# Start-up path: early layer-norm statistics, first-batch row loads split by head pair, PE warm-up, and the reordering around them

A Trainium2 kernel in raw Bass, reviewed for correctness before it was run.

## The reference

~~~python
import numpy as np
import jax
import jax.numpy as jnp
def _softmax(x, axis=-1):
    return jax.nn.softmax(x, axis=axis)
def _gelu(x):
    return jax.nn.gelu(x, approximate=True)
def _silu(x):
    return jax.nn.silu(x)
def _sigmoid(x):
    return jax.nn.sigmoid(x)
def _layernorm(x, axis=-1, eps=1e-05):
    m = jnp.mean(x, axis=axis, keepdims=True)
    v = jnp.var(x, axis=axis, keepdims=True)
    return (x - m) / jnp.sqrt(v + eps)
def _scatter_add(tgt, idx, src, axis=0):
    return tgt.at[idx].add(src)
def _segment_sum(src, seg, n):
    return jax.ops.segment_sum(src, seg, n)
kernel_name = 'mk_seq_preln_d1_jaxref_r8_4bca52'
def setup_inputs(seed: int=0):
    np.random.seed(seed)
    _w = jnp.asarray
    def _L0_attn_setup():
        import jax, jax.numpy as jnp
        import numpy as np
        ROPE_BASE = 10000.0
        def _rope_tables(T, head_dim, dtype):
            inv_freq = 1.0 / ROPE_BASE ** (jnp.arange(0, head_dim, 2, dtype=jnp.float32) / head_dim)
            freqs = jnp.arange(T, dtype=jnp.float32)[:, None] * inv_freq[None, :]
            freqs = jnp.repeat(freqs, 2, axis=-1)
            return (jnp.cos(freqs).astype(dtype), jnp.sin(freqs).astype(dtype))
        def _rotate_half(x):
            x = x.reshape(x.shape[:-1] + (-1, 2))
            x1, x2 = (x[..., 0], x[..., 1])
            return jnp.stack((-x2, x1), axis=-1).reshape(x.shape[:-2] + (-1,))
        def _apply_rope(x, cos, sin):
            return x * cos[None, None] + _rotate_half(x) * sin[None, None]
        key = jax.random.key(seed)
        k1, k2, k3 = jax.random.split(key, 3)
        B, T, C = (4, 256, 128)
        x = jax.random.normal(k1, (B, T, C), dtype=jnp.float32)
        W_attn = jax.random.normal(k2, (C, 3 * C), dtype=jnp.float32) * 0.02
        W_proj = jax.random.normal(k3, (C, C), dtype=jnp.float32) * 0.02
        return {'x': x, 'W_attn': W_attn, 'W_proj': W_proj}
    _L0_attn_in = _L0_attn_setup()
    def _L0_ffn_setup():
        import jax, jax.numpy as jnp
        import numpy as np
        from jax.scipy.special import logsumexp
        EPS = 1e-06
        SINKHORN_ITERS = 8
        TEMPERATURE = 1.0
        def sinkhorn(logits):
            t = jnp.log(jnp.clip(logits, EPS)) / TEMPERATURE
            for _ in range(SINKHORN_ITERS):
                t = t - logsumexp(t, axis=-2, keepdims=True)
                t = t - logsumexp(t, axis=-1, keepdims=True)
            return jnp.exp(t)
        key = jax.random.key(seed)
        k1, k2, k3 = jax.random.split(key, 3)
        b, n, d, e, h = (4, 512, 128, 8, 1)
        x = jax.random.normal(k1, (b, n, d), dtype=jnp.float32)
        gate_w = jax.random.normal(k2, (h, d, e), dtype=jnp.float32)
        experts = jax.random.normal(k3, (e, d, d), dtype=jnp.float32) * 0.02
        return {'x': x, 'gate_w': gate_w, 'experts': experts}
    _L0_ffn_in = _L0_ffn_setup()
    _d = {'L0_attn_x': _L0_attn_in['x'], 'L0_attn_W_attn': _L0_attn_in['W_attn'], 'L0_attn_W_proj': _L0_attn_in['W_proj'], 'L0_ffn_gate_w': _L0_ffn_in['gate_w'], 'L0_ffn_experts': _L0_ffn_in['experts']}
    _x0 = _d['L0_attn_x']
    _d['L0_attn_x'] = jax.random.normal(jax.random.fold_in(jax.random.key(seed), 1), (8, 512, 128), dtype=_x0.dtype)
    del _x0
    return _d
def reference(L0_attn_x, L0_attn_W_attn, L0_attn_W_proj, L0_ffn_gate_w, L0_ffn_experts):
    def _L0_attn_ref(x, W_attn, W_proj):
        import jax, jax.numpy as jnp
        import numpy as np
        ROPE_BASE = 10000.0
        def _rope_tables(T, head_dim, dtype):
            inv_freq = 1.0 / ROPE_BASE ** (jnp.arange(0, head_dim, 2, dtype=jnp.float32) / head_dim)
            freqs = jnp.arange(T, dtype=jnp.float32)[:, None] * inv_freq[None, :]
            freqs = jnp.repeat(freqs, 2, axis=-1)
            return (jnp.cos(freqs).astype(dtype), jnp.sin(freqs).astype(dtype))
        def _rotate_half(x):
            x = x.reshape(x.shape[:-1] + (-1, 2))
            x1, x2 = (x[..., 0], x[..., 1])
            return jnp.stack((-x2, x1), axis=-1).reshape(x.shape[:-2] + (-1,))
        def _apply_rope(x, cos, sin):
            return x * cos[None, None] + _rotate_half(x) * sin[None, None]
        B, T, C = x.shape
        n_head = 16
        hd = C // n_head
        qkv = x @ W_attn
        q, k, v = jnp.split(qkv, 3, axis=-1)
        q = q.reshape(B, T, n_head, hd).transpose(0, 2, 1, 3)
        k = k.reshape(B, T, n_head, hd).transpose(0, 2, 1, 3)
        v = v.reshape(B, T, n_head, hd).transpose(0, 2, 1, 3)
        cos, sin = _rope_tables(T, hd, x.dtype)
        q = _apply_rope(q, cos, sin)
        k = _apply_rope(k, cos, sin)
        att = jnp.einsum('bhqd,bhkd->bhqk', q, k) * (1.0 / jnp.sqrt(jnp.array(hd, dtype=x.dtype)))
        causal = jnp.tril(jnp.ones((T, T), dtype=bool))
        att = jnp.where(causal[None, None], att, jnp.array(-jnp.inf, dtype=att.dtype))
        att = jax.nn.softmax(att, axis=-1)
        y = jnp.einsum('bhqk,bhkd->bhqd', att, v)
        y = y.transpose(0, 2, 1, 3).reshape(B, T, C)
        return y @ W_proj
    def _L0_ffn_ref(x, gate_w, experts):
        import jax, jax.numpy as jnp
        import numpy as np
        from jax.scipy.special import logsumexp
        EPS = 1e-06
        SINKHORN_ITERS = 8
        TEMPERATURE = 1.0
        def sinkhorn(logits):
            t = jnp.log(jnp.clip(logits, EPS)) / TEMPERATURE
            for _ in range(SINKHORN_ITERS):
                t = t - logsumexp(t, axis=-2, keepdims=True)
                t = t - logsumexp(t, axis=-1, keepdims=True)
            return jnp.exp(t)
        b, n, d = x.shape
        h, _, e = gate_w.shape
        m = n // e
        xh = x[:, None]
        gate_logits = jnp.einsum('bhnd,hde->bhne', xh, gate_w)
        gates = sinkhorn(gate_logits)
        g = jnp.swapaxes(gates, -1, -2)
        gv, idx = jax.lax.top_k(g, m)
        gate_values = jnp.swapaxes(gv, -1, -2)
        routed_indices = jnp.swapaxes(idx, -1, -2)
        hard_gates = (gate_values > 0.5).astype(x.dtype)
        bi = jnp.arange(b)[:, None, None, None]
        hi = jnp.arange(h)[None, :, None, None]
        routed = xh[bi, hi, routed_indices]
        experts4 = experts[:, None, :, :]
        out = jnp.einsum('bhmei,ehio->bhmeo', routed, experts4)
        out = out * hard_gates[..., None]
        y = jnp.zeros_like(xh).at[bi, hi, routed_indices].set(out)
        return y[:, 0]
    x = L0_attn_x
    x = x + _L0_attn_ref(_layernorm(x, axis=-1), L0_attn_W_attn, L0_attn_W_proj)
    x = x + _L0_ffn_ref(_layernorm(x, axis=-1), L0_ffn_gate_w, L0_ffn_experts)
    return x
_drawn_inputs = setup_inputs
def setup_inputs(seed=0):
    import zlib
    import numpy as np
    out = dict(_drawn_inputs(seed))
    spreads = {}
    factors = {'L0_attn_W_attn': 5.65, 'L0_attn_W_proj': 3.685}
    for name, (base, spread) in spreads.items():
        noise = np.random.default_rng([zlib.crc32(name.encode()), seed]).standard_normal(out[name].shape)
        drawn = base * np.exp(spread * noise) if base else spread * noise
        out[name] = jnp.asarray(drawn.astype(out[name].dtype))
    for name, factor in factors.items():
        out[name] = (out[name] * factor).astype(out[name].dtype)
    return out
~~~

## The kernel before

This version passed the check below.

Parts that the change does not touch are left out, as marked.

~~~python
import numpy as np
import concourse.bass as bass
from concourse import mybir
from contextlib import ExitStack
F32 = mybir.dt.float32
F16 = mybir.dt.float16
BF16 = mybir.dt.bfloat16
U32 = mybir.dt.uint32
ACT = mybir.ActivationFunctionType
ALU = mybir.AluOpType
AX = mybir.AxisListType
B, T, C = 8, 512, 128
H, HD = 16, 8
E = 8
P = 128
TB = T // P
PAIRS = H // 2
TOPK = T // E
SINKHORN_ITERS = 8
MID = B * E - 2
LN_EPS = 1e-5
CLIP_EPS = 1e-6
Q_PART = [0, 0, 0, 1, 1, 2]
K_PART = [1, 0, 2, 0, 1, 0]
SLOTS = [[slice(0, 3), slice(3, 5), slice(5, 6)], [slice(1, 6, 2), slice(0, 5, 4), slice(2, 3)]]
PRODUCTS = len(Q_PART)
HEAD_ROWS = len(Q_PART) * HD
ROWS_K = 2 * HEAD_ROWS
MAX_ROW = ROWS_K
ALL_K = MAX_ROW + 8
VS = HD + 1
VKB = H * VS + 32
STEP = [("w", 8), ("n", 0), ("n", 1), ("v", 0), ("u", 0), ("w", 9), ("x", 0), ("u", 1), ("u", 2),
        ("v", 3), ("u", 3), ("mx", 0), ("v", 1), ("v", 2), ("u", 4), ("c", 0), ("x", 1), ("u", 5),
        ("c", 1), ("u", 6), ("c", 2), ("x", 2), ("u", 7), ("c", 3), ("c", 4), ("c", 5), ("x", 3),
        ("ot", 0), ("c", 6), ("u", 8), ("c", 7), ("u", 9), ("x", 4)]
LAST_V = [i for kind, i in STEP if kind == "v"][-1]
EXTRAS = {(0, 1): "xnT n", (0, 2): "q n", (0, 3): "qs n", (0, 4): "k n", (1, 0): "ks n",
          (1, 1): "yT p", (1, 2): "proj p", (1, 3): "v n", (2, 4): "xn2T p", (3, 2): "logits p"}
ROTATE = {(0, "c", 4): 0, (1, "u", 2): 1}
CUT = {(1, "x", 0): (0, 0), (1, "v", 1): (1, 0), (1, "c", 1): (1, 1), (1, "u", 6): (0, 1),
       (1, "x", 3): (1, 2)}
CUT_V = {(1, "c", 4): (0, 2)}
PART_ORDER = [(0, 0), (1, 0), (1, 1), (0, 1), (1, 2), (0, 2)]
SUBTRACT = {(1, "u", 2): (1, 0), (1, "u", 3): (0, 0), (1, "c", 1): (0, 1), (1, "u", 6): (1, 1)}
NORMALIZE = (0, "w", 9)
# ... lines 47 to 49 left out
UNITS = [[(3, i, 0)] for i in range(4)] + [[(2, i, 0), (0, i, 3 * P)] for i in range(4)] + \
        [[(1, 2 * i, 0), (1, 2 * i + 1, 2 * P)] for i in range(2)]
NU = len(UNITS)
CHUNKS = [[(i, 0, 0)] for i in range(4)] + [[(i, 1, 0), (i, 3, 3 * P)] for i in range(4)] + \
         [[(2 * i, 2, 0), (2 * i + 1, 2, 2 * P)] for i in range(2)]
NC = len(CHUNKS)
AT = {(i, kb): (c, col) for c, parts in enumerate(CHUNKS) for i, kb, col in parts}
BANK = [0, 1, 2, 0, 1, 2, 0, 1, 2, 1]
BACK = [4, 2, 4, 3, 3, 3, 3, 3, 3, 2]
NZ = 8
ZEROED = {0: 2, 1: 6, 3: 6, 2: 8}
# ... lines 61 to 71 left out
MISC = _shared_bank_order()
MISC_START = ["xnT n"]
MISC_END = ["ot3 p", "yT p", "proj p", "xn2T p", "logits p"]
PREV = sum(m.endswith("p") for m in MISC)
NEXT = sum(m.endswith("n") for m in MISC)
DIRECT = 5
STORED = DIRECT * TB
SHARE = [[3], [3], [3], [2, 3], [2, 3]]
OTHERS = [[t for t in range(TB) if t not in own] for own in SHARE]
DENSE_END, DENSE_SINK = 3, SINKHORN_ITERS
# ... lines 82 to 101 left out
def build(nc, x_in, w_qkv, w_swap, w_proj, gate_w, experts, rope, tri, ident, small, out):
    ctx = ExitStack()
    with ctx:
        def sb(name, shape, dt=F32):
            return ctx.enter_context(nc.sbuf_tensor(name, shape, dt))
        def sem(name):
            return ctx.enter_context(nc.semaphore(name))
        YS = sb("YS", [P, 22 * E * C])
# ... lines 110 to 119 left out
        KZ = [[arena([P, PAIRS, T], BF16) for h in range(2)] for i in range(2)]
        QP = [arena([P, PAIRS, T], BF16) for i in range(2)]
        PT = [arena([P, NC, T]) for i in range(2)]
        assert STORED * E * C <= taken[0] <= 22 * E * C
        WQKV = sb("WQKV", [P, 3 * C])
        WSWAP = sb("WSWAP", [P, 2 * C])
        WPROJ = sb("WPROJ", [P, C])
        WGATE = sb("WGATE", [P, E])
        WEXP = sb("WEXP", [P, E, C])
        ROPE = sb("ROPE", [P, 4, T])
        TRI = sb("TRI", [P, T])
        IDF = sb("IDF", [P, P])
        IDB = sb("IDB", [P, P], BF16)
        SMALL = sb("SMALL", [P, T + 2 * B * E - 2 + E])
        RANKC = sb("RANKC", [P, 2 * B * E - 2], BF16)
        ONES = sb("ONES", [P, P])
        NHALF = sb("NHALF", [P, B * TB])
        ONER = sb("ONER", [2, PAIRS // 2, T], BF16)
        X = sb("X", [P, B * TB, C])
        LG = sb("LG", [P, B * TB, E])
        VP = [sb(f"VP{i}", [P, TB * VKB]) for i in range(2)]
        XN = sb("XN", [P, TB, C])
        XNT = sb("XNT", [P, T])
        ST = sb("ST", [P, B * TB, 6])
        MV = sb("MV", [P, B * TB, 2])
        RSTD = sb("RSTD", [P, B * TB])
        SHIFT = sb("SHIFT", [P, B * TB])
        TC = sb("TC", [P, T])
        TS = sb("TS", [P, T])
        RES = [sb(f"RES{w}", [P, T]) for w in range(2)]
        PARTS = [sb(f"PARTS{w}", [P, 3, T], BF16) for w in range(2)]
        MX = [sb(f"MX{i}", [P, 16]) for i in range(2)]
        NMX = sb("NMX", [P, 8, 2, 2], BF16)
        JUNK = [sb(f"JUNK{i}", [P, T], BF16) for i in range(3)]
        OT = sb("OT", [P, T])
        RSUM = sb("RSUM", [P, TB, 4])
        Y = sb("Y", [P, TB, C])
        YT = sb("YT", [P, T])
# ... lines 158 to 163 left out
        KT = sb("KT", [P, B, TB, E])
        PROD = sb("PROD", [P, 2, TB, B * E // 2])
        GATES = sb("GATES", [P, TB, B, E])
        SCALED = sb("SCALED", [P, B, TB, E])
        RINV = sb("RINV", [P, B * TB])
        RSC = sb("RSC", [P, B * TB])
        CSUM = sb("CSUM", [P, B, E])
        CSC = sb("CSC", [P, B, E])
        GT = [sb(f"GT{i}", [B * E, T]) for i in range(2)]
        TOPV = [sb(f"TOPV{i}", [B * E, 8]) for i in range(2)]
        TOPI = sb("TOPI", [B * E, TOPK], U32)
        TOPF = sb("TOPF", [B * E, 2, TOPK])
        IT = sb("IT", [P, B * E // 2])
        TOKEN = sb("TOKEN", [P, T], F16)
        OH = [sb(f"OH{i}", [P, T], BF16) for i in range(4)]
        RT = sb("RT", [B * E, T])
        KEY = sb("KEY", [P, TB * B, E])
        KMAX = sb("KMAX", [P, B * TB])
        HARD = sb("HARD", [P, B * TB, E])
        OPEN = sb("OPEN", [P, TB * B, E])
        W = sb("W", [P, TB * B * E])
        XS = [sb(f"XS{i}", [P, T]) for i in range(2)]
        WY = [YS[:, E * C * n:E * C * n + E * C].rearrange("p (e c) -> p e c", e=E)
# ... lines 187 to 190 left out
        CHB = ctx.enter_context(nc.psum_tensor("CHB", [P, 3 * T], F32))
        ROWB = ctx.enter_context(nc.psum_tensor("ROWB", [P, 3 * T], F32))
        CH = [CHB[:, T * i:T * i + T] for i in range(3)]
        ROWP = [ROWB[:, T * i:T * i + T] for i in range(3)]
        PVB = ctx.enter_context(nc.psum_tensor("PVB", [P, T], F32))
        MB = ctx.enter_context(nc.psum_tensor("MB", [P, T], F32))
        MBH = MB[:, :].bitcast(BF16)
        MB4 = MB[:, :].rearrange("p (a c) -> p a c", a=TB)
        SUMS = (MB, PVB)
        FIRSTB = ROWP + CH[0:2]
        EXPB = [CHB[:, 0:2 * T], ROWB[:, 0:2 * T]]
        DIRECTB = [(CH[0], CH[1]), (ROWP[0], ROWP[1]), (CH[2], PVB[:, :]), (ROWP[2], MB[:, :])]
        xn2_dram = nc.dram_tensor("xn2_scratch", [B, P, T], F32, kind="Internal").ap()
        scratch = nc.dram_tensor("parts_scratch", [2, 2, PRODUCTS, HD, 2, PAIRS, T], BF16, kind="Internal").ap()
        ident_loaded = sem("ident_loaded")
        x_first = sem("x_first_loaded")
        x_rest = sem("x_rest_loaded")
        weights = sem("weights_loaded")
        tables = sem("tables_loaded")
        later_weights = sem("later_weights_loaded")
        first_full = sem("first_projections")
        built = sem("constants_built")
        first_turned = sem("first_turned")
        one_rows = sem("one_rows_loaded")
        rows_ready = sem("score_rows_ready")
        row_max = sem("row_max_done")
# ... lines 217 to 224 left out
        misc_free = sem("misc_free")
        ln_stats = sem("ln_stats")
        ln_rstd = sem("ln_rstd")
        xn_ready = sem("xn_ready")
        ln2_stats = sem("ln2_stats")
        ln2_rstd = sem("ln2_rstd")
# ... lines 231 to 233 left out
        xn2_saved = sem("xn2_saved")
        stored = [sem("q_stored"), sem("k_stored")]
        loaded = [sem("q_loaded"), sem("k_loaded")]
        sink_prod = [sem(f"sinkhorn_product_{h}") for h in range(2)]
        sink_sum = [sem(f"sinkhorn_sum_{h}") for h in range(2)]
# ... lines 239 to 263 left out
        def batches(eng, one):
# ... lines 265 to 268 left out
            one(Batch(B - 1, 1, nxt=False))
        def store_part(queue, b, par, w, n):
            queue.wait_ge(part[w], 3 * b + n + 1)
            dst = scratch[w, par][SLOTS[w][n]].rearrange("s d h a t -> (d h a) s t")
            queue.dma_start(dst, PARTS[w][:, n:n + 1, :].to_broadcast([P, dst.shape[1], T])).then_inc(stored[w], 16)
        def load_rows(queue, b, par, w):
            queue.wait_ge(stored[w], 48 * b + 48)
            for h in range(2):
                rows = (QP[par] if w == 0 else KZ[par][h])[:, :, :].rearrange("p a t -> p (a t)")
                queue.dma_start(rows[HEAD_ROWS * h:HEAD_ROWS * h + HEAD_ROWS, :],
                                scratch[w, par, :, :, h].rearrange("s d a t -> (s d) (a t)")).then_inc(loaded[w], 16)
        @block.sync
        def _(sp):
            xv = x_in.rearrange("b (t p) c -> b p t c", p=P)
            Xv = [X[:, TB * b:TB * b + TB, :] for b in range(B)]
            sp.dma_start(Xv[0], xv[0]).then_inc(x_first, 16)
            sp.dma_start(IDF[:, :], ident).then_inc(ident_loaded, 16)
            sp.dma_start(WQKV[:, :], w_qkv).then_inc(weights, 16)
            sp.dma_start(WSWAP[:, :], w_swap).then_inc(weights, 16)
            sp.dma_start(ROPE[:, :, :], rope).then_inc(weights, 16)
            sp.dma_start(TRI[:, :], tri).then_inc(tables, 16)
            sp.dma_start(SMALL[:, :], small).then_inc(tables, 16)
            sp.dma_start(WPROJ[:, :], w_proj).then_inc(later_weights, 16)
            sp.dma_start(WGATE[:, :], gate_w).then_inc(later_weights, 16)
            for b in range(1, B):
                sp.dma_start(Xv[b], xv[b]).then_inc(x_rest, 16)
            sp.dma_start(WEXP[:, :, :], experts.rearrange("e d o -> d e o")).then_inc(later_weights, 16)
            sp.wait_ge(built, 8)
            for i in range(2):
                for h in range(2):
                    for j in range(2):
                        r = MAX_ROW + 4 * j + 2 * h
                        sp.dma_start(KZ[i][h][r:r + 2, j:PAIRS:2, :], ONER[:, :, :]).then_inc(one_rows, 16)
            for n in range(3):
                store_part(sp, 0, 0, 0, n)
            load_rows(sp, 0, 0, 0)
            def one(bt):
                if bt.nxt:
                    for w, n in PART_ORDER:
                        store_part(sp, bt.b + 1, 1 - bt.par, w, n)
                    if bt.prev:
                        sp.wait_ge(chunk_ready, 4 * NC * bt.b)
                    load_rows(sp, bt.b + 1, 1 - bt.par, 0)
                    load_rows(sp, bt.b + 1, 1 - bt.par, 1)
                if bt.prev:
                    save_xn2(bt)
# ... lines 315 to 330 left out
            for b in list(range(DIRECT, B)) + list(range(DIRECT)):
                if b >= DIRECT:
                    sp.wait_ge(chain, TB * E * (b - DIRECT + 1))
                else:
                    own, others = by_now(b)
                    own = min(own + own % 2, by_now(DIRECT - 1)[0])
# ... lines 337 to 340 left out
        @block.tensor
        def _(pe):
            def misc(bt, name):
                n = bt.misc(name)
                if not isinstance(n, int) or n > 0:
                    pe.wait_ge(misc_free, n)
            def score_rows(b, par, s, u):
                n = 4 * NU * b + NU * s + u
                if s == 0 and u == 0:
                    pe.wait_ge(loaded[0], 32 * b + 32)
                    pe.wait_ge(loaded[1], 32 * b + 32)
                if not isinstance(b, int) or n >= BACK[u]:
                    pe.wait_ge(row_max, n + 1 - BACK[u])
                for qb, i, col in UNITS[u]:
                    pair, keys = 2 * s + i // 2, P * (qb + 1)
                    last = pe.matmul(ROWP[BANK[u]][:, col:col + keys], QP[par][0:ROWS_K, pair, P * qb:keys],
                                     KZ[par][i % 2][0:ROWS_K, pair, 0:keys], start=True, stop=True)
                last.then_inc(rows_ready, 1)
            def chunk(b, par, s, c, bt):
                n = 4 * NC * b + NC * s + c
                if c == 0:
                    pe.wait_ge(misc_free, bt.misc(f"mx{s}") + 1)
                if not isinstance(b, int) or n >= BACK[c]:
                    pe.wait_ge(exp_done, n + 1 - BACK[c])
                for i, kb, col in CHUNKS[c]:
                    pair, n = 2 * s + i // 2, T - P * kb
                    last = pe.matmul(CH[BANK[c]][:, col:col + n], KZ[par][i % 2][0:ALL_K, pair, P * kb:P * kb + P],
                                     QP[par][0:ALL_K, pair, P * kb:T], start=True, stop=True)
                last.then_inc(chunk_ready, 1)
            def values(b, par, s, kb):
                pe.wait_ge(causal_done, NZ * (4 * b + s) + ZEROED[kb])
                if kb == 0 and not (isinstance(b, int) and 4 * b + s == 0):
                    pe.wait_ge(pv_copied, 4 * b + s)
                for i in range(4):
                    c, col = AT[i, kb]
                    v = VKB * kb + VS * (4 * s + i)
                    last = pe.matmul(PVB[32 * i:32 * i + 32, P * kb:T], VP[par][:, v:v + 32],
                                     PT[s % 2][:, c, col:col + T - P * kb],
                                     start=(kb == 0), stop=(kb == LAST_V))
                if kb == LAST_V:
                    last.then_inc(pv_done, 1)
            def transposes(src):
                for t in range(TB):
                    last = pe.transpose(MB[:, P * t:P * t + P], src(t), IDF[:, :])
                return last
            def out_transposed(bt, b, s, name):
# ... lines 387 to 396 left out
            def xn_transposed(bt):
                misc(bt, "xnT")
                pe.wait_ge(xn_ready, bt.b + 2)
                transposes(lambda t: XN[:, t, :]).then_inc(misc_full, 1)
            def project(bt, name, weight):
# ... lines 402 to 416 left out
                transposes(lambda t: Y[:, t, :]).then_inc(misc_full, 1)
            def proj(bt): by_tiles(bt, "proj", YT, WPROJ[:, :], C)
            def xn2_transposed(bt):
                misc(bt, "xn2T")
                pe.wait_ge(xn2_ready, bt.b)
                transposes(lambda t: XN2[:, t, :]).then_inc(misc_full, 1)
            def logits(bt): by_tiles(bt, "logits", XN2S, WGATE[:, :], E)
            extras = {"xnT": xn_transposed, "q": q, "qs": qs, "k": k, "ks": ks, "v": v,
                      "yT": y_transposed, "proj": proj, "xn2T": xn2_transposed, "logits": logits}
            pe.wait_ge(ident_loaded, 16)
            start = Batch(-1, 1, order=MISC_START)
            xn_transposed(start)
            pe.wait_ge(weights, 48)
            pe.wait_ge(misc_free, 1)
            for w, bank in zip((WQKV[:, 0:C], WSWAP[:, 0:C], WQKV[:, C:2 * C], WSWAP[:, C:2 * C]), FIRSTB):
                pe.matmul(bank, w, XNT[:, :], start=True, stop=True).then_inc(first_full, 1)
            for t in range(TB):
                last = pe.matmul(FIRSTB[4][:, C * t:C * t + C], XNT[:, P * t:P * t + P], WQKV[:, 2 * C:3 * C],
                                 start=True, stop=True)
            last.then_inc(first_full, 1)
            pe.wait_ge(later_weights, 48)
            pe.wait_ge(built, 8)
            for u in range(NU):
                score_rows(0, 0, 0, u)
            pe.wait_ge(one_rows, 128)
            def one(bt):
                b, par = bt.b, bt.par
                for s in range(4):
                    nb, npar, ns = (b, par, s + 1) if s < 3 else (b + 1, 1 - par, 0)
                    vb, vpar, vs = (b, par, s - 1) if s > 0 else (b - 1, 1 - par, 3)
                    has_next, has_values = s < 3 or bt.nxt, s > 0 or bt.prev
                    for kind, i in STEP:
                        if kind == "u" and has_next:
                            score_rows(nb, npar, ns, i)
                        elif kind == "mx":
                            max_rows(bt, b, s)
                        elif kind == "c":
                            chunk(b, par, s, i, bt)
                        elif kind == "w" and has_values:
                            chunk(vb, vpar, vs, i, bt)
                        elif kind == "v" and has_values:
                            values(vb, vpar, vs, i)
                        elif kind == "ot" and has_values:
                            out_transposed(bt, vb, vs, f"ot{vs}")
                        elif kind == "x" and bt.extra(s, i):
                            extras[bt.extra(s, i)](bt)
            batches(pe, one)
# ... lines 464 to 515 left out
            pe.transpose(MB[:, 0:B * E], TOPF[:, :, :].rearrange("p a j -> p (a j)"),
                         IDF[0:B * E, 0:B * E]).then_inc(it_ready, 1)
            pe.sem_inc(onehot_used, 4)
            for j in range(B * E // 2):
# ... lines 520 to 528 left out
        def _(act):
            def take(bt, name, dst, src):
                act.wait_ge(misc_full, bt.misc(name) + 1)
                act.activation(dst, src, ACT.Copy).then_inc(misc_free, 1)
            def xn_taken(bt): take(bt, "xnT", XNT[:, :], MB[:, :])
            def v_taken(bt):
                dst = VP[1 - bt.par][:, :].rearrange("p (t v) -> p t v", t=TB)[:, :, 0:H * VS]
                act.wait_ge(misc_full, bt.misc("v") + 1)
                spread_v(dst, MB4).then_inc(misc_free, 1)
            def spread_v(dst, src):
# ... lines 539 to 542 left out
            def normalize_x(b):
                for t in range(TB):
                    tile = bass.ds(TB * b + t, 1)
                    last = act.activation(XN[:, t, :], X[:, tile, :].rearrange("p a c -> p (a c)"), ACT.Identity,
                                          scale=RSTD[:, tile], bias=SHIFT[:, tile])
                last.then_inc(xn_ready, 1)
            def normalize_x2(b):
                act.wait_ge(ln2_rstd, b + 1)
                for t in range(TB):
                    last = act.activation(XN2[:, t, :], X[:, bass.ds(TB * b + t, 1), :].rearrange("p a c -> p (a c)"),
                                          ACT.Identity, scale=RSTD2[:, t:t + 1], bias=SHIFT2[:, t:t + 1])
                last.then_inc(xn2_ready, 1)
            def y_taken(bt): take(bt, "yT", YT[:, :], MB[:, :])
            def xn2_taken(bt):
                if not isinstance(bt.b, int) or bt.b > 1:
                    act.wait_ge(xn2_saved, 16 * bt.b - 16)
                take(bt, "xn2T", XN2S[:, :], MB[:, :])
            def cut(b, w, i):
                act.wait_ge(resid[w], 3 * b + i + 1)
                if i == 0 and not (isinstance(b, int) and b == 0):
                    act.wait_ge(stored[w], 48 * b)
                act.activation(PARTS[w][:, i, :], RES[w][:, :], ACT.Copy).then_inc(part[w], 1)
            def exps(b, s, c):
                act.wait_ge(chunk_ready, 4 * NC * b + NC * s + c + 1)
                if c == 0 and not (isinstance(b, int) and 4 * b + s < 2):
                    act.wait_ge(pv_done, 4 * b + s - 1)
                act.activation(PT[s % 2][:, c, :], CH[BANK[c]], ACT.Exp).then_inc(exp_done, 1)
            def max_rows_taken(bt, par, s):
                take(bt, f"mx{s}", QP[par][MAX_ROW:ALL_K, 2 * s:2 * s + 2, :],
                     MBH[MAX_ROW:ALL_K, 0:T].unsqueeze(1).to_broadcast([ALL_K - MAX_ROW, 2, T]))
            def values_taken(b, s):
                act.wait_ge(pv_done, 4 * b + s + 1)
                act.activation(OT[:, :], PVB[:, :], ACT.Copy).then_inc(pv_copied, 1)
            extras = {"xnT": xn_taken, "v": v_taken, "yT": y_taken, "xn2T": xn2_taken}
            start = Batch(-1, 1, order=MISC_START)
            xn_taken(start)
            act.wait_ge(built, 8)
            act.wait_ge(first_full, 5)
            spread_v(VP[0][:, :].rearrange("p (t v) -> p t v", t=TB)[:, :, 0:H * VS],
                     FIRSTB[4].rearrange("p (a c) -> p a c", a=TB))
            for n in range(3):
                store_part(act, 0, 0, 1, n)
            load_rows(act, 0, 0, 1)
            def one(bt):
                for s in range(4):
                    vb, vs = (bt.b, s - 1) if s > 0 else (bt.b - 1, 3)
                    for kind, i in STEP:
                        if kind == "c":
                            exps(bt.b, s, i)
                        elif kind == "w" and (s > 0 or bt.prev):
                            exps(vb, vs, i)
                        elif kind == "mx":
                            max_rows_taken(bt, bt.par, s)
                        elif (kind, i) == ("v", LAST_V) and (s > 0 or bt.prev):
                            values_taken(vb, vs)
                        elif kind == "x" and bt.extra(s, i) in extras:
                            extras[bt.extra(s, i)](bt)
                        if bt.nxt and (s, kind, i) in CUT:
                            cut(bt.b + 1, *CUT[s, kind, i])
                        if bt.nxt and (s, kind, i) == NORMALIZE:
                            normalize_x(bt.b + 1)
                        if bt.prev and (s, kind, i) == NORMALIZE2:
                            normalize_x2(bt.b - 1)
            act.wait_ge(ln_rstd, 2)
            batches(act, one)
            end = Batch(B, 0, order=MISC_END)
            def copy_outputs(n):
                act.wait_ge(y_full, n + 1)
                act.activation(YS[:, E * C * n:E * C * n + E * C], EXPB[n % 2], ACT.Copy).then_inc(y_copied, 1)
            exps(B - 1, 3, 8)
            exps(B - 1, 3, 9)
# ... lines 614 to 619 left out
            for n in range(2, STORED):
                copy_outputs(n)
            act.wait_ge(w_ready, 1)
            order = [(b, t) for b in range(DIRECT) for t in OTHERS[b]]
            for j, (b, t) in enumerate(order):
                if j >= 2:
                    act.wait_ge(folded, 4 * (j - 2) + 1)
                for e in range(E):
                    last = act.activation(WY[j % 2][:, e, :], outputs(TB * b + t, e), ACT.Copy, scale=weight(b, t, e))
                last.then_inc(weighted, 1)
        @block.gpsimd
        def _(pool):
            pool.memset(NHALF[:, :], -0.5)
            pool.memset(ONES[:, :], 1.0).then_inc(built, 1)
            def rstd(n, stats, mv, dst, shift, done):
                pool.wait_ge(stats, n)
                pool.nop(nofuse=True)
                pool.tensor_scalar(dst, mv[:, :, 1], LN_EPS, None, ALU.add)
                pool.tensor_scalar(shift, mv[:, :, 0], -1.0, None, ALU.mult)
                pool.drain()
                pool.tensor_tensor(dst, dst, NHALF[:, 0:dst.shape[1]], ALU.pow)
                pool.drain()
                pool.tensor_tensor(shift, shift, dst, ALU.mult).then_inc(done, 1)
            def rotate(bt, w):
                b = bt.b + 1
                pool.wait_ge(misc_free, bt.misc(("qs", "ks")[w]) + 1)
                if not (isinstance(b, int) and b == 0):
                    pool.wait_ge(part[w], 3 * b)
                pool.tensor_tensor(RES[w][:, :], TC[:, :], TS[:, :], ALU.add).then_inc(resid[w], 1)
            def subtract(b, w, i):
                pool.wait_ge(part[w], 3 * b + i + 1)
                pool.tensor_tensor(RES[w][:, :], RES[w][:, :], PARTS[w][:, i, :], ALU.subtract).then_inc(resid[w], 1)
            def causal(b, s, z):
                c = z + 2 if z >= 2 else 2 * z + 1
                pool.wait_ge(exp_done, 4 * NC * b + NC * s + c + 1)
                pool.nop(nofuse=True)
                if z < 2:
                    v = PT[s % 2][:, c - 1:c + 1, 0:P]
                else:
                    cols = [col // P for _, _, col in CHUNKS[c]]
                    v = PT[s % 2][:, c, :].rearrange("p (a t) -> p a t", a=TB)[:, 0:TB:cols[1] - cols[0], :]
                pool.affine_select(out=v, in_=v, pattern=[[0, 2], [1, P]], compare_op=ALU.is_ge, fill=0.0,
                                   base=0, channel_multiplier=-1).then_inc(causal_done, 1)
            rstd(1, ln_stats, MV[:, 0:TB], RSTD[:, 0:TB], SHIFT[:, 0:TB], ln_rstd)
            pool.memset(ONER[:, :, :], 1.0).then_inc(built, 1)
            for i in range(2):
                pool.memset(KZ[i][1][:, :, :].rearrange("p a t -> p (a t)").bitcast(U32), 0).then_inc(built, 1)
            rstd(2, ln_stats, MV[:, TB:], RSTD[:, TB:], SHIFT[:, TB:], ln_rstd)
            def one(bt):
                for s in range(4):
                    for kind, i in STEP:
                        vb, vs = (bt.b, s - 1) if s > 0 else (bt.b - 1, 3)
                        if kind == "c" and (i >= 4 or i % 2 == 1):
                            causal(bt.b, s, i - 2 if i >= 4 else i // 2)
                        if kind == "w" and (s > 0 or bt.prev):
                            causal(vb, vs, i - 2)
                        if bt.nxt and (s, kind, i) in ROTATE:
                            rotate(bt, ROTATE[s, kind, i])
                        if bt.nxt and (s, kind, i) in SUBTRACT:
                            subtract(bt.b + 1, *SUBTRACT[s, kind, i])
                        if bt.prev and (s, kind, i) == RSTD2_AT:
                            rstd(bt.b, ln2_stats, MV2, RSTD2[:, :], SHIFT2[:, :], ln2_rstd)
            batches(pool, one)
            causal(B - 1, 3, 6)
            causal(B - 1, 3, 7)
            rstd(B, ln2_stats, MV2, RSTD2[:, :], SHIFT2[:, :], ln2_rstd)
            order = [(b, t) for b in range(DIRECT) for t in OTHERS[b]]
            for j, (b, t) in enumerate(order):
                x = X[:, TB * b + t, :]
                pool.wait_ge(weighted, j + 1)
                pool.tensor_tensor(SUM4[:, :, :], WY[j % 2][:, 0:4, :], WY[j % 2][:, 4:8, :], ALU.add).then_inc(folded, 1)
                pool.wait_ge(folded, 4 * j + 1)
                pool.tensor_tensor(SUM2[:, :, :], SUM4[:, 0:2, :], SUM4[:, 2:4, :], ALU.add).then_inc(folded, 1)
                pool.wait_ge(folded, 4 * j + 2)
                pool.tensor_tensor(SUM1[:, :], SUM2[:, 0, :], SUM2[:, 1, :], ALU.add).then_inc(folded, 1)
                pool.wait_ge(folded, 4 * j + 3)
                pool.tensor_tensor(x, SUM1[:, :], x, ALU.add).then_inc(folded, 1)
        @block.vector
        def _(dve):
            dve.memset(KZ[0][0][:, :, :].rearrange("p a t -> p (a t)").bitcast(U32), 0).then_inc(built, 1)
            dve.memset(KZ[1][0][:, :, :].rearrange("p a t -> p (a t)").bitcast(U32), 0).then_inc(built, 1)
            def tile_of(b, t):
                return X[:, bass.ds(4 * b + t, 1), :].rearrange("p a c -> p (a c)")
            def statistics(tiles, st, mv, done):
                for t, x in enumerate(tiles):
                    dve.bn_stats(out=st[:, t, :], in_=x)
# ... lines 706 to 709 left out
            def cut(b, w, i):
                dve.wait_ge(resid[w], 3 * b + i + 1)
                if i == 0:
                    dve.wait_ge(stored[w], 48 * b)
                dve.tensor_copy(PARTS[w][:, i, :], RES[w][:, :]).then_inc(part[w], 1)
            def turn(bt, name, i, w, dst):
# ... lines 716 to 754 left out
            def statistics2(bt):
                b = bt.b - 1
                dve.wait_ge(misc_free, bt.misc("proj") + 1)
                dve.nop(nofuse=True)
                statistics([tile_of(b, t) for t in range(TB)], ST2, MV2, ln2_stats)
            def clip_logits(bt):
                dve.wait_ge(misc_full, bt.misc("logits") + 1)
# ... lines 762 to 766 left out
            dve.wait_ge(x_first, 16)
            statistics([X[:, t, :] for t in range(TB)], ST[:, 0:TB], MV[:, 0:TB], ln_stats)
            dve.wait_ge(ln_rstd, 1)
            for t in range(TB):
                last = dve.tensor_scalar(XN[:, t, :], X[:, t, :], MV[:, t, 0:1], RSTD[:, t:t + 1], ALU.subtract, ALU.mult)
            last.then_inc(xn_ready, 1)
            for i in range(2):
                dve.memset(VP[i][:, :], 1.0).then_inc(built, 1)
            dve.wait_ge(ident_loaded, 16)
            dve.tensor_copy(IDB[:, :], IDF[:, :])
            dve.wait_ge(weights, 48)
            def first_turn(i):
                dve.wait_ge(first_full, i + 1)
                if i == 2:
                    dve.wait_ge(resid[0], 1)
                last = dve.tensor_tensor((TC, TS)[i % 2][:, :], FIRSTB[i], ROPE[:, i, :], ALU.mult)
                if i % 2 == 1:
                    last.then_inc(first_turned, 1)
            def first_sum(w):
                dve.wait_ge(first_turned, w + 1)
# ... lines 787 to 803 left out
            first_sum(1)
            first_cut(1, 0)
            first_subtract(1, 0)
            first_cut(1, 1)
            first_subtract(1, 1)
            first_cut(1, 2)
            dve.wait_ge(tables, 32)
            dve.tensor_copy(RANKC[:, :], SMALL[:, T:T + 2 * B * E - 2])
            dve.tensor_copy(TOKEN[:, :], SMALL[:, 0:T])
            dve.wait_ge(x_rest, 16 * (B - 1))
            statistics([X[:, t, :] for t in range(TB, B * TB)], ST[:, TB:], MV[:, TB:], ln_stats)
            for u in range(NU):
                row_maxima(0, 0, u)
            def one(bt):
                b, par = bt.b, bt.par
                for s in range(4):
                    nb, npar, ns = (b, par, s + 1) if s < 3 else (b + 1, 1 - par, 0)
                    has_next, has_values = s < 3 or bt.nxt, s > 0 or bt.prev
                    for kind, i in STEP:
                        if kind == "u" and has_next:
                            row_maxima(nb, ns, i)
                        elif kind == "n":
                            minus_max(b, s, i)
                        elif kind == "ot" and has_values:
                            out_taken(bt, (s - 1) % 4)
                        elif kind == "x" and bt.extra(s, i) in extras:
                            extras[bt.extra(s, i)](bt)
                        if bt.nxt and (s, kind, i) in CUT_V:
                            cut(bt.b + 1, *CUT_V[s, kind, i])
                        if bt.prev and (s, kind, i) == STATISTICS2:
                            statistics2(bt)
            batches(dve, one)
# ... lines 836 to 843 left out
            def halves(h):
                n = B // 2
                bs = slice(n * h, n * h + n)
                return (KT[:, bs, :, :], SCALED[:, bs, :, :],
                        PROD[:, h, :, :].rearrange("p t (b e) -> p b t e", b=n),
                        RINV[:, n * TB * h:n * TB * h + n * TB], RSC[:, n * TB * h:n * TB * h + n * TB], CSC[:, bs, :])
            def rows(v):
                return v.rearrange("p (b t) -> p b t", t=TB).unsqueeze(3).to_broadcast([P, B // 2, TB, E])
            lg4 = LG[:, :, :].rearrange("p (b t) e -> p b t e", b=B)
# ... lines 853 to 858 left out
            for h in range(2):
                kt, _, prod, _, rsc, _ = halves(h)
                dve.tensor_tensor(prod, kt, rows(rsc), ALU.mult).then_inc(sink_prod[h], 1)
            def rescale(i, h, steps, last=False):
                kt, scaled, prod, rinv, rsc, csc = halves(h)
# ... lines 864 to 903 left out
            ROUNDS = TOPK // 8
# ... lines 905 to 966 left out
_OUT = (B, T, C)
# ... lines 968 to 989 left out
def kernel(L0_attn_x, L0_attn_W_attn, L0_attn_W_proj, L0_ffn_gate_w, L0_ffn_experts):
# ... lines 991 to 1004 left out
    args = [nc.dram_tensor(f"in_{name}", a.shape, mybir.dt.from_np(a.dtype), kind="ExternalInput").ap()
            for name, a in arrays.items()]
    out = nc.dram_tensor("out_0", _OUT, F32, kind="ExternalOutput").ap()
# ... lines 1008 to 1011 left out
~~~

## The change

The change shortens the stretch before the batch loop. Batch 0's score rows are loaded in two pieces, head pairs 0–1 first, so that the first score matmuls need only the first piece and the rest arrives before step s=1. Statistics for batches 1 and 2 are taken on VectorE while it would otherwise wait for weights, and the large GpSimd memsets are held until the first normalisation is done. Dummy transposes into the idle PVB bank keep TensorE busy before its first real work.

~~~diff
--- before.py
+++ after.py
@@ -27,8 +27,9 @@
 HEAD_ROWS = len(Q_PART) * HD
 ROWS_K = 2 * HEAD_ROWS
 MAX_ROW = ROWS_K
 ALL_K = MAX_ROW + 8
+EARLY = 2
 VS = HD + 1
 VKB = H * VS + 32
 STEP = [("w", 8), ("n", 0), ("n", 1), ("v", 0), ("u", 0), ("w", 9), ("x", 0), ("u", 1), ("u", 2),
         ("v", 3), ("u", 3), ("mx", 0), ("v", 1), ("v", 2), ("u", 4), ("c", 0), ("x", 1), ("u", 5),
@@ -203,8 +204,9 @@
         xn2_dram = nc.dram_tensor("xn2_scratch", [B, P, T], F32, kind="Internal").ap()
         scratch = nc.dram_tensor("parts_scratch", [2, 2, PRODUCTS, HD, 2, PAIRS, T], BF16, kind="Internal").ap()
         ident_loaded = sem("ident_loaded")
         x_first = sem("x_first_loaded")
+        x_second = sem("x_second_loaded")
         x_rest = sem("x_rest_loaded")
         weights = sem("weights_loaded")
         tables = sem("tables_loaded")
         later_weights = sem("later_weights_loaded")
@@ -276,8 +278,13 @@
             for h in range(2):
                 rows = (QP[par] if w == 0 else KZ[par][h])[:, :, :].rearrange("p a t -> p (a t)")
                 queue.dma_start(rows[HEAD_ROWS * h:HEAD_ROWS * h + HEAD_ROWS, :],
                                 scratch[w, par, :, :, h].rearrange("s d a t -> (s d) (a t)")).then_inc(loaded[w], 16)
+        def first_rows(queue, w, lo, hi):
+            for h in range(2):
+                rows = (QP[0] if w == 0 else KZ[0][h])[HEAD_ROWS * h:HEAD_ROWS * h + HEAD_ROWS, lo:hi, :]
+                queue.dma_start(rows, scratch[w, 0, :, :, h, lo:hi, :].rearrange("s d a t -> (s d) a t")
+                                ).then_inc(loaded[w], 16)
         @block.sync
         def _(sp):
             xv = x_in.rearrange("b (t p) c -> b p t c", p=P)
             Xv = [X[:, TB * b:TB * b + TB, :] for b in range(B)]
@@ -290,19 +297,22 @@
             sp.dma_start(SMALL[:, :], small).then_inc(tables, 16)
             sp.dma_start(WPROJ[:, :], w_proj).then_inc(later_weights, 16)
             sp.dma_start(WGATE[:, :], gate_w).then_inc(later_weights, 16)
             for b in range(1, B):
-                sp.dma_start(Xv[b], xv[b]).then_inc(x_rest, 16)
+                sp.dma_start(Xv[b], xv[b]).then_inc(x_second if b <= EARLY else x_rest, 16)
             sp.dma_start(WEXP[:, :, :], experts.rearrange("e d o -> d e o")).then_inc(later_weights, 16)
+            for n in range(3):
+                store_part(sp, 0, 0, 0, n)
+            sp.wait_ge(stored[0], 48)
+            first_rows(sp, 0, 0, 2)
+            sp.wait_ge(stored[1], 48)
+            first_rows(sp, 0, 2, PAIRS)
             sp.wait_ge(built, 8)
             for i in range(2):
                 for h in range(2):
                     for j in range(2):
                         r = MAX_ROW + 4 * j + 2 * h
                         sp.dma_start(KZ[i][h][r:r + 2, j:PAIRS:2, :], ONER[:, :, :]).then_inc(one_rows, 16)
-            for n in range(3):
-                store_part(sp, 0, 0, 0, n)
-            load_rows(sp, 0, 0, 0)
             def one(bt):
                 if bt.nxt:
                     for w, n in PART_ORDER:
                         store_part(sp, bt.b + 1, 1 - bt.par, w, n)
@@ -346,10 +356,14 @@
                     pe.wait_ge(misc_free, n)
             def score_rows(b, par, s, u):
                 n = 4 * NU * b + NU * s + u
                 if s == 0 and u == 0:
-                    pe.wait_ge(loaded[0], 32 * b + 32)
-                    pe.wait_ge(loaded[1], 32 * b + 32)
+                    first = isinstance(b, int) and b == 0
+                    pe.wait_ge(loaded[0], 32 if first else 32 * b + 64)
+                    pe.wait_ge(loaded[1], 32 if first else 32 * b + 64)
+                elif isinstance(b, int) and b == 0 and (s, u) == (1, 0):
+                    pe.wait_ge(loaded[0], 64)
+                    pe.wait_ge(loaded[1], 64)
                 if not isinstance(b, int) or n >= BACK[u]:
                     pe.wait_ge(row_max, n + 1 - BACK[u])
                 for qb, i, col in UNITS[u]:
                     pair, keys = 2 * s + i // 2, P * (qb + 1)
@@ -422,9 +436,13 @@
                 transposes(lambda t: XN2[:, t, :]).then_inc(misc_full, 1)
             def logits(bt): by_tiles(bt, "logits", XN2S, WGATE[:, :], E)
             extras = {"xnT": xn_transposed, "q": q, "qs": qs, "k": k, "ks": ks, "v": v,
                       "yT": y_transposed, "proj": proj, "xn2T": xn2_transposed, "logits": logits}
+            def warm_up(n):
+                for _ in range(n):
+                    pe.transpose(PVB[:, 0:P], IDF[:, :], IDF[:, :])
             pe.wait_ge(ident_loaded, 16)
+            warm_up(18)
             start = Batch(-1, 1, order=MISC_START)
             xn_transposed(start)
             pe.wait_ge(weights, 48)
             pe.wait_ge(misc_free, 1)
@@ -435,8 +453,10 @@
                                  start=True, stop=True)
             last.then_inc(first_full, 1)
             pe.wait_ge(later_weights, 48)
             pe.wait_ge(built, 8)
+            pe.wait_ge(stored[1], 48)
+            warm_up(16)
             for u in range(NU):
                 score_rows(0, 0, 0, u)
             pe.wait_ge(one_rows, 128)
             def one(bt):
@@ -581,9 +601,11 @@
             spread_v(VP[0][:, :].rearrange("p (t v) -> p t v", t=TB)[:, :, 0:H * VS],
                      FIRSTB[4].rearrange("p (a c) -> p a c", a=TB))
             for n in range(3):
                 store_part(act, 0, 0, 1, n)
-            load_rows(act, 0, 0, 1)
+            act.wait_ge(stored[1], 48)
+            first_rows(act, 1, 0, 2)
+            first_rows(act, 1, 2, PAIRS)
             def one(bt):
                 for s in range(4):
                     vb, vs = (bt.b, s - 1) if s > 0 else (bt.b - 1, 3)
                     for kind, i in STEP:
@@ -660,12 +682,13 @@
                     v = PT[s % 2][:, c, :].rearrange("p (a t) -> p a t", a=TB)[:, 0:TB:cols[1] - cols[0], :]
                 pool.affine_select(out=v, in_=v, pattern=[[0, 2], [1, P]], compare_op=ALU.is_ge, fill=0.0,
                                    base=0, channel_multiplier=-1).then_inc(causal_done, 1)
             rstd(1, ln_stats, MV[:, 0:TB], RSTD[:, 0:TB], SHIFT[:, 0:TB], ln_rstd)
+            pool.wait_ge(xn_ready, 1)
             pool.memset(ONER[:, :, :], 1.0).then_inc(built, 1)
             for i in range(2):
                 pool.memset(KZ[i][1][:, :, :].rearrange("p a t -> p (a t)").bitcast(U32), 0).then_inc(built, 1)
-            rstd(2, ln_stats, MV[:, TB:], RSTD[:, TB:], SHIFT[:, TB:], ln_rstd)
+            rstd(3, ln_stats, MV[:, TB:], RSTD[:, TB:], SHIFT[:, TB:], ln_rstd)
             def one(bt):
                 for s in range(4):
                     for kind, i in STEP:
                         vb, vs = (bt.b, s - 1) if s > 0 else (bt.b - 1, 3)
@@ -773,8 +796,11 @@
             for i in range(2):
                 dve.memset(VP[i][:, :], 1.0).then_inc(built, 1)
             dve.wait_ge(ident_loaded, 16)
             dve.tensor_copy(IDB[:, :], IDF[:, :])
+            early = TB * EARLY + TB
+            dve.wait_ge(x_second, 16 * EARLY)
+            statistics([X[:, t, :] for t in range(TB, early)], ST[:, TB:early], MV[:, TB:early], ln_stats)
             dve.wait_ge(weights, 48)
             def first_turn(i):
                 dve.wait_ge(first_full, i + 1)
                 if i == 2:
@@ -809,10 +835,10 @@
             first_cut(1, 2)
             dve.wait_ge(tables, 32)
             dve.tensor_copy(RANKC[:, :], SMALL[:, T:T + 2 * B * E - 2])
             dve.tensor_copy(TOKEN[:, :], SMALL[:, 0:T])
-            dve.wait_ge(x_rest, 16 * (B - 1))
-            statistics([X[:, t, :] for t in range(TB, B * TB)], ST[:, TB:], MV[:, TB:], ln_stats)
+            dve.wait_ge(x_rest, 16 * (B - 1 - EARLY))
+            statistics([X[:, t, :] for t in range(early, B * TB)], ST[:, early:], MV[:, early:], ln_stats)
             for u in range(NU):
                 row_maxima(0, 0, u)
             def one(bt):
                 b, par = bt.b, bt.par
~~~

## The check

The check is the build for the chip, then a run in the instruction-level simulator with its race detector on. The run must end, and the outputs must be finite and agree with the reference within bounds. The ways it can end:

A. it passes
B. a data race: two accesses to the same memory (SBUF, PSUM or DRAM) that nothing orders, a PSUM bank conflict among them
C. a semaphore race: a wait that different increments can meet, or an increment or clear that is not ordered with a wait and can change what the wait sees
D. deadlock or hang: instructions wait on each other for ever, whether the build finds the cycle, the simulator stops, or the run times out
E. NaN or inf turns up in an output or on the way
F. wrong values: finite, but they differ from the reference by more than the check allows
G. a read of memory that was never written or still holds another tile's data, or an access out of bounds
H. the build refuses the kernel: no space, an operand or instruction that the hardware rules do not allow, or a check of the builder such as low-precision accumulation
I. the chip stops the program with an error

## The review, before the run

**Row loads and `loaded` (least trusted).** Batch 0 used to issue two DMAs per operand, and the wait of 32 needed both. Now `first_rows` runs twice per operand, each time with h=0 and h=1. That makes four DMAs, each adding 16 to the same `loaded[w]`, for a total of 64.

PE starts on `pe.wait_ge(loaded[0], 32 if first else 32 * b + 64)`, and likewise for `loaded[1]`. The value 32 is meant to say that pairs 0–1 have landed for both heads.

On ACT the calls are adjacent: `first_rows(act, 1, 0, 2)` then `first_rows(act, 1, 2, PAIRS)`. No wait on `loaded[1]` lies between them, so all four DMAs can be in flight while PE waits.

SP has `sp.wait_ge(stored[1], 48)` between its two calls. That waits for ACT's K stores and says nothing about the first two Q loads.

The Trainium skill's page "DMA: Bandwidth & Descriptors" says completion is not FIFO per issuing engine. It also says that in-flight DMAs sharing a semaphore can meet a wait with each other's partial increments. So 32 can be a mixture from all four. `score_rows(0, 0, 0, u)` could then read pairs 0 or 1 of QP[0] or KZ[0] before they land.

The first piece is 96 KiB per DMA and the second 288 KiB, so the usual order is probably right and the values good. Nothing enforces that order, and a race detector should object to the wait. `x_second` got its own semaphore for this kind of split; `loaded` did not.

**Other `loaded` counts.** The wait of 64 at (s,u)=(1,0) needs all four DMAs. Batch b≥1 totals 64+32b, matching `32 * b + 64`. Batch 1's loads depend on its stores, which depend on batch 1's projections that PE issues after the 64 wait. Safe.

**`stored`.** The waits of 48 need all three stores. Batch 1's first store of each operand needs a cut that itself waits `stored[w]` at 48. The scratch reads follow the wait on the matching `stored`. Safe.

**KZ zeroing and one-rows.** ACT waits `built` at 8 before loading KZ. SP still waits `built` before its ONER DMAs. The moved Q loads touch only QP[0], which has no memset. Chunks read the extra rows after `one_rows` at 128. Safe.

**Statistics.** `x_second` collects 2×16=32, matching `16 * EARLY`. `x_rest` collects 5×16=80, matching `16 * (B - 1 - EARLY)`. `ln_stats` now reaches 3, and the later call became `rstd(3, ...)`. The slices TB:12 and 12:32 cover tiles 4–31. ACT's `ln_rstd` wait of 2 still means all batches are ready. Safe.

**Deadlock.** Pool's `xn_ready` wait needs VectorE's first normalisation, which needs only the first rstd that Pool has already issued. SP has queued every input load, WEXP included, before it blocks on part[0]. PE's `stored[1]` wait needs ACT, which needs `first_full` at 5, signalled earlier by PE. No cycle.

**PSUM.** Warm-up transposes write PVB[:, 0:128] on PE alone, after `ident_loaded`. The first values matmul there uses `start=(kb == 0)`, and kb=0 is first in STEP. No other engine reads PVB at start-up. Safe.

**Shapes.** Source and destination of `first_rows` are both [48, hi-lo, 512]; (s d) merges with one stride. For s=0, `pair = 2 * s + i // 2` gives pairs 0 and 1. Safe.

**Numerics.** Arithmetic is unchanged.

Chances: A 17%, B 7%, C 69%, D 2%, E 1%, F 1%, G 1%, H 1%, I 1%.

Forecast: C

## The result

The version failed with a semaphore race.

~~~text
SemaphoreRace: PE (I-305) waits for semaphore $135 q_loaded >= 32, which can be met by SP (I-76) (incremented it to 16), SP (I-77) (incremented it to 32) and also by SP (I-77) (incremented it to 32), SP (I-79) (incremented it to 48): on hardware the wait may pass after either.
~~~

## The repair

A later version passed the same check. Against the failing version:

~~~diff
--- before.py
+++ after.py
@@ -229,18 +229,19 @@
         ln_rstd = sem("ln_rstd")
         xn_ready = sem("xn_ready")
         ln2_stats = sem("ln2_stats")
         ln2_rstd = sem("ln2_rstd")
         xn2_ready = sem("xn2_ready")
         resid = [sem("q_residual"), sem("k_residual")]
         part = [sem("q_part"), sem("k_part")]
         xn2_saved = sem("xn2_saved")
         stored = [sem("q_stored"), sem("k_stored")]
+        first_loaded = [sem("q_first_loaded"), sem("k_first_loaded")]
         loaded = [sem("q_loaded"), sem("k_loaded")]
         sink_prod = [sem(f"sinkhorn_product_{h}") for h in range(2)]
         sink_sum = [sem(f"sinkhorn_sum_{h}") for h in range(2)]
         sink_step = [sem(f"sinkhorn_step_{h}") for h in range(2)]
         gt_ready = sem("gates_transposed")
         top_found = sem("top_eight_found")
         top_placed = sem("top_eight_placed")
         top_removed = sem("top_eight_removed")
         topi_ready = sem("top_indices")
@@ -277,19 +278,19 @@
             queue.wait_ge(stored[w], 48 * b + 48)
             for h in range(2):
                 rows = (QP[par] if w == 0 else KZ[par][h])[:, :, :].rearrange("p a t -> p (a t)")
                 queue.dma_start(rows[HEAD_ROWS * h:HEAD_ROWS * h + HEAD_ROWS, :],
                                 scratch[w, par, :, :, h].rearrange("s d a t -> (s d) (a t)")).then_inc(loaded[w], 16)
         def first_rows(queue, w, lo, hi):
             for h in range(2):
                 rows = (QP[0] if w == 0 else KZ[0][h])[HEAD_ROWS * h:HEAD_ROWS * h + HEAD_ROWS, lo:hi, :]
                 queue.dma_start(rows, scratch[w, 0, :, :, h, lo:hi, :].rearrange("s d a t -> (s d) a t")
-                                ).then_inc(loaded[w], 16)
+                                ).then_inc((first_loaded if lo == 0 else loaded)[w], 16)
         @block.sync
         def _(sp):
             xv = x_in.rearrange("b (t p) c -> b p t c", p=P)
             Xv = [X[:, TB * b:TB * b + TB, :] for b in range(B)]
             sp.dma_start(Xv[0], xv[0]).then_inc(x_first, 16)
             sp.dma_start(IDF[:, :], ident).then_inc(ident_loaded, 16)
             sp.dma_start(WQKV[:, :], w_qkv).then_inc(weights, 16)
             sp.dma_start(WSWAP[:, :], w_swap).then_inc(weights, 16)
             sp.dma_start(ROPE[:, :, :], rope).then_inc(weights, 16)
@@ -352,23 +353,23 @@
         def _(pe):
             def misc(bt, name):
                 n = bt.misc(name)
                 if not isinstance(n, int) or n > 0:
                     pe.wait_ge(misc_free, n)
             def score_rows(b, par, s, u):
                 n = 4 * NU * b + NU * s + u
                 if s == 0 and u == 0:
                     first = isinstance(b, int) and b == 0
-                    pe.wait_ge(loaded[0], 32 if first else 32 * b + 64)
-                    pe.wait_ge(loaded[1], 32 if first else 32 * b + 64)
+                    pe.wait_ge(first_loaded[0] if first else loaded[0], 32 if first else 32 * b + 32)
+                    pe.wait_ge(first_loaded[1] if first else loaded[1], 32 if first else 32 * b + 32)
                 elif isinstance(b, int) and b == 0 and (s, u) == (1, 0):
-                    pe.wait_ge(loaded[0], 64)
-                    pe.wait_ge(loaded[1], 64)
+                    pe.wait_ge(loaded[0], 32)
+                    pe.wait_ge(loaded[1], 32)
                 if not isinstance(b, int) or n >= BACK[u]:
                     pe.wait_ge(row_max, n + 1 - BACK[u])
                 for qb, i, col in UNITS[u]:
                     pair, keys = 2 * s + i // 2, P * (qb + 1)
                     last = pe.matmul(ROWP[BANK[u]][:, col:col + keys], QP[par][0:ROWS_K, pair, P * qb:keys],
                                      KZ[par][i % 2][0:ROWS_K, pair, 0:keys], start=True, stop=True)
                 last.then_inc(rows_ready, 1)
             def chunk(b, par, s, c, bt):
                 n = 4 * NC * b + NC * s + c
~~~

## Which parts matter

Each of these was run through the same check:

- only the part of the repair at lines 238 to 238 (from `loaded = [sem("q_loaded"), sem("k_loaded")]`) of the failing version: failed with a semaphore race, as before
- the repair without its part at lines 286 to 286 (from `).then_inc(loaded[w], 16)`) of the failing version: deadlocked ("DeadlockException: Deadlock detected! / simulate(): machine quiescent with 17 timeline(s) still parked — deadlock: /   core 0 I-2458: parked on SemWait { wait: SyncWait { sync_type: semaphore, id: 120, ant_name: Some("misc_full"), wait_mode: sem_ge_imm, wait_value: Some(2), wait_reg: None }, receive_overhead_ns: 8 }")
- the repair without its part at lines 361 to 365 (from `pe.wait_ge(loaded[0], 32 if first else 32 * b + 64)`) of the failing version: deadlocked ("DeadlockException: Deadlock detected! / simulate(): machine quiescent with 17 timeline(s) still parked — deadlock: /   core 0 I-2458: parked on SemWait { wait: SyncWait { sync_type: semaphore, id: 120, ant_name: Some("misc_full"), wait_mode: sem_ge_imm, wait_value: Some(2), wait_reg: None }, receive_overhead_ns: 8 }")

## Why

**The fault.** `first_rows` issues one DMA per h, and every one ends in `.then_inc(loaded[w], 16)`. For Q, SP calls `first_rows(sp, 0, 0, 2)`, then `sp.wait_ge(stored[1], 48)`, then `first_rows(sp, 0, 2, PAIRS)`. Four DMAs therefore add 16 each to `loaded[0]`, 64 in all.

PE's first score unit waits `pe.wait_ge(loaded[0], 32 if first else 32 * b + 64)`, so 32 is enough. Any two of the four completions make 32. Only two of them, pairs 0–1 with h=0 and h=1, bring the data for s=0.

**The message.** By code order, I-76 and I-77 are the two DMAs of the first piece, and I-79 is the first DMA of the second piece. I-78 would be the `stored[1]` wait between them. The message prints no source names, so this mapping is a reading of the numbers.

The tool gives two ways to meet `q_loaded >= 32`: I-76 with I-77, or I-77 with I-79. In-flight DMAs sharing a semaphore can also meet the wait with each other's partial increments; with 32 made up that way the h=0 half of pairs 0–1 need not have landed, and `score_rows(0, 0, 0, 0)` may read those QP[0] rows. The wait on `stored[1]` orders SP after ACT's K stores. It does not wait for I-76.

The K side has the same form on ACT, with no wait at all between its two calls. The message names only `q_loaded`, whose wait stands first in PE's code. No run shown reports K on its own.

**The repair.** `first_loaded` gets its own pair of semaphores. The increment becomes `.then_inc((first_loaded if lo == 0 else loaded)[w], 16)`, and PE's first wait becomes `first_loaded[...] >= 32`. Only two DMAs ever raise each `first_loaded`, to exactly 32, so the wait needs both. `loaded` now gets 32 from the second piece, so the wait at (1,0) drops from 64 to 32 and later batches return to `32 * b + 32`. This cures the fault: the wait now names the data it protects.

**The parts.**
- The declaration alone failed as before, since nothing used it.
- Without the changed increment, PE waits for `first_loaded[0]` to reach 32 and nothing raises it. The run deadlocked.
- Without the changed waits, all of batch 0 raises `loaded[0]` only to 32. PE then parks at `score_rows(0, 0, 1, 0)` on 64. That step, `("u", 0)` of s=0, comes in code before every "mx" and "x" step. The missing 32 would come from batch 1's loads, which need batch 1's Q stores. Those need the projection "q n", at (0, 2), which PE issues after the wait. The run deadlocked.

Both deadlock messages show an instruction parked on `misc_full` at 2. The start transposes give 1, and the next increment lies beyond PE's parked wait. The printed text does not name that instruction's engine or PE's own wait, so the chain is read from the code.

The increment and the waits are thus both necessary, and both need the declaration. The repair without the declaration was not run. The warm-up, `x_second`, `rstd(3, ...)` and Pool's `xn_ready` wait are unchanged in the version that passed, so none of them had to change to cure this failure.

## On a chip

It could do harm. The Trainium skill's page "DMA: Bandwidth & Descriptors" says DMAs from one issuing engine need not complete in FIFO order, and that two in-flight DMAs sharing a semaphore were seen on trn2 to pass a wait while data was still stale. PE could then multiply QP[0] or KZ[0] rows not yet loaded, and the row maxima that VectorE takes from those scores could be wrong with no error. The chunks that feed the exponentials come after PE's wait of 64, so they read loaded rows; how far a wrong maximum would reach the output is not shown, and no run on a chip is shown.

## The review in hindsight

The review was right. It counted four DMAs on `loaded[w]` against a wait of 32, and it did not accept issue order as completion order. It also saw that `sp.wait_ge(stored[1], 48)` "says nothing about the first two Q loads". That closed the one apparent excuse on the Q side, where the tool then reported the race.

It compared the split with `x_second`, which did get its own semaphore, and so pointed at the form the repair took. It gave the K side on ACT as the barer case, while the tool named Q; both were covered, so this is no flaw.

The count of 64 at (1,0), and the argument that batch 1's loads come only after it, agree with the later runs: with the second piece alone on `loaded` and the wait left at 64, the program deadlocked.

## What to carry to other kernels

When one load is split so that a consumer may start on the first piece, give that piece its own semaphore. A wait for part of the total on a shared semaphore can be met by the later piece's DMAs, even when they were issued afterwards from the same queue. A wait placed between the two issues helps only if passing it implies that the first piece has completed. After moving increments to a new semaphore, recount every wait on both semaphores, because here changing only the increments or only the waits deadlocked.
